# A change to a kernel

A Trainium2 kernel in Tile for eight cores. Each change is traced through the code before it is run; then its result is given, and at the end why.

## The inputs

From the reference program:

~~~python
kernel_name = 'mk_flamingo_gated_d1_seqx_r4_231fa4'
~~~

The reference program's inputs, by name, type and shape, before any split over the cores:

~~~text
x: bfloat16 [8, 512, 256]
ctx_1024: bfloat16 [8, 512, 256]
g_xattn: bfloat16 [1]
g_ffn: bfloat16 [1]
L0_xattn_Wq: bfloat16 [256, 256]
L0_xattn_Wkv: bfloat16 [256, 512]
L0_xattn_Wout: bfloat16 [256, 256]
L0_xattn_bout: bfloat16 [256]
L0_ffn_w_red: bfloat16 [256, 16]
L0_ffn_wg: bfloat16 [8, 16]
L0_ffn_w1: bfloat16 [8, 256, 1024]
L0_ffn_b1: bfloat16 [8, 1024]
L0_ffn_w2: bfloat16 [8, 1024, 256]
L0_ffn_b2: bfloat16 [8, 256]
~~~

## The kernel

This version passes the check below.

~~~python
import concourse.bass as bass
import concourse.tile as tile
from concourse import mybir
import concourse.bass_isa as bisa
from concourse.kernels.custom_comms.mesh import tile_mesh_allgather_device
F32 = mybir.dt.float32
BF = mybir.dt.bfloat16
F16 = mybir.dt.float16
I32 = mybir.dt.int32
ALU = mybir.AluOpType
ACTF = mybir.ActivationFunctionType
AX = mybir.AxisListType
ENG = mybir.EngineType
SAFE = 75.0
def input_shard_spec():
    b = (("core_a", "core_b", "hbm"), None, None)
    return {"x": b, "ctx_1024": b}
def kernel(tc, ins, outs):
    nc = tc.nc
    V, S, G, T = nc.vector, nc.scalar, nc.gpsimd, nc.tensor
    x_d = ins["x"].rearrange("o (j p) d -> p (o j) d", p=128)
    c_d = ins["ctx_1024"].rearrange("o (j p) d -> p (o j) d", p=128)
    from contextlib import ExitStack
    with ExitStack() as st:
        cst = st.enter_context(tc.tile_pool(name="cst", bufs=1))
        wk = st.enter_context(tc.tile_pool(name="wk", bufs=1))
        psx = st.enter_context(ExitStack())
        ps = psx.enter_context(tc.tile_pool(name="ps", bufs=2, space=bass.MemoryType.PSUM))
        def big(name, dt=F32, shape=(128, 2, 512)):
            return ps.tile(list(shape), dt, name=name, tag="big", bufs=2)
        def one(name, dt=F32, shape=(128, 512)):
            return ps.tile(list(shape), dt, name=name, tag="one", bufs=3)
        x_sb = cst.tile([128, 4, 256], BF, name="x_sb")
        c_sb = cst.tile([128, 4, 256], BF, name="c_sb")
        wkv = cst.tile([128, 2, 512], BF, name="wkv")
        wq = cst.tile([128, 2, 256], BF, name="wq")
        wo = cst.tile([128, 2, 256], BF, name="wo")
        wred = cst.tile([128, 2, 16], BF, name="wred")
        wg = cst.tile([8, 16], BF, name="wg")
        b1 = cst.tile([128, 1024], BF, name="b1")
        b2 = cst.tile([128, 256], BF, name="b2")
        bo = cst.tile([128, 256], BF, name="bo")
        gx = cst.tile([128, 2], BF, name="gx")
        w1 = cst.tile([128, 8, 2, 1024], BF, name="w1")
        w2 = cst.tile([128, 8, 8, 256], BF, name="w2")
        nc.sync.dma_start(out=x_sb[:], in_=x_d)
        nc.scalar.dma_start(out=c_sb[:], in_=c_d)
        nc.sync.dma_start(out=wq[:], in_=ins["L0_xattn_Wq"][:, :].rearrange("(k p) f -> p k f", p=128))
        nc.scalar.dma_start(out=wkv[:], in_=ins["L0_xattn_Wkv"][:, :].rearrange("(k p) f -> p k f", p=128))
        idb = cst.tile([128, 128], BF, name="idb")
        V.memset(idb[:], 1.0)
        G.affine_select(out=idb[:], in_=idb[:], pattern=[[-1, 128]], compare_op=ALU.is_equal, fill=0.0, base=0, channel_multiplier=1)
        mhalf = cst.tile([128, 4], F32, name="mhalf")
        V.memset(mhalf[:], -0.5)
        warm = wk.tile([128, 1], F32, name="warm")
        S.activation(warm[:], mhalf[:, 0:1], ACTF.Exp)
        hme = cst.tile([128, 8, 128], BF, name="hme")
        V.memset(hme[:], 1.0)
        G.affine_select(out=hme[:], in_=hme[:], pattern=[[-16, 8], [0, 128]], compare_op=ALU.is_ge, fill=0.0, base=0, channel_multiplier=1)
        G.affine_select(out=hme[:], in_=hme[:], pattern=[[16, 8], [0, 128]], compare_op=ALU.is_ge, fill=0.0, base=15, channel_multiplier=-1)
        vaug = cst.tile([128, 8, 16, 17], BF, name="vaug")
        V.memset(vaug[:, :, :, 16:17], 1.0)
        cT = cst.tile([128, 2, 512], BF, name="cT")
        xT = cst.tile([128, 2, 512], BF, name="xT")
        xn = cst.tile([128, 4, 256], BF, name="xn")
        kT = cst.tile([128, 2, 1024], BF, name="kT")
        qT = cst.tile([128, 2, 512], BF, name="qT")
        QE = cst.tile([128, 2, 8, 512], BF, name="QE", tag="r16")
        mv4 = wk.tile([128, 4, 2], F32, name="mv4")
        st4 = wk.tile([128, 4, 6], F32, name="st4")
        rs4 = wk.tile([128, 4], F32, name="rs4")
        def ln1(a, b):
            for j in range(a, b):
                V.bn_stats(out=st4[:, j], in_=x_sb[:, j])
            for j in range(a, b):
                V.bn_aggr(out=mv4[:, j], in_=st4[:, j])
            V.tensor_scalar(out=rs4[:, a:b], in0=mv4[:, a:b, 1], scalar1=1e-5, scalar2=None, op0=ALU.add)
            G.tensor_tensor(out=rs4[:, a:b], in0=rs4[:, a:b], in1=mhalf[:, a:b], op=ALU.pow)
            for j in range(a, b):
                V.tensor_scalar(out=xn[:, j], in0=x_sb[:, j], scalar1=mv4[:, j, 0:1], scalar2=rs4[:, j:j + 1], op0=ALU.subtract, op1=ALU.mult)
            n = 128 * (b - a)
            p = one("ptx", BF, (128, 2, n))
            for j in range(a, b):
                for k in range(2):
                    T.transpose(p[:, k, 128 * (j - a):128 * (j - a) + 128], xn[:, j, 128 * k:128 * k + 128], idb[:])
            V.tensor_copy(xT[:, :, 128 * a:128 * b], p[:])
        def proj(dst, w, col, src, eng):
            n = src.shape[-1]
            p = one("pp")
            for k in range(2):
                T.matmul(p[:, 0:n], lhsT=w[:, k, col:col + 128], rhs=src[:, k], start=k == 0, stop=k == 1)
            if eng is S:
                S.copy(dst, p[:, 0:n])
            else:
                V.tensor_copy(dst, p[:, 0:n])
        def vproj(src, base, half):
            p = one("pv")
            for jj in range(2):
                j = half * 2 + jj
                for k in range(2):
                    T.matmul(p[:, 256 * jj:256 * jj + 256], lhsT=src[:, k, 128 * j:128 * j + 128], rhs=wkv[:, k, 256:512],
                             start=jj == 0 and k == 0, stop=k == 1, skip_group_check=True)
            V.tensor_copy(vaug[:, base + 2 * half:base + 2 * half + 2, :, 0:16],
                          p[:].rearrange("p (a h d) -> p a h d", a=2, h=16))
        def expand(a, b):
            for hf in range(2):
                for t in range(a, b):
                    V.tensor_tensor(
                        out=QE[:, hf, :, 128 * t:128 * t + 128],
                        in0=qT[:, hf, 128 * t:128 * t + 128].unsqueeze(1).to_broadcast([128, 8, 128]),
                        in1=hme[:],
                        op=ALU.mult,
                    )
        pt = big("pt", BF, (128, 2, 512))
        for j in range(4):
            for k in range(2):
                T.transpose(pt[:, k, 128 * j:128 * j + 128], c_sb[:, j, 128 * k:128 * k + 128], idb[:])
        for k in range(2):
            S.copy(cT[:, k], pt[:, k])
        ln1(0, 1)
        for hf in range(2):
            proj(qT[:, hf, 0:128], wq, 128 * hf, xT[:, :, 0:128], V)
        for hf in range(2):
            proj(kT[:, hf, 0:512], wkv, 128 * hf, cT, S)
        expand(0, 1)
        vproj(cT, 0, 0)
        ln1(1, 4)
        vproj(cT, 0, 1)
        for hf in range(2):
            proj(kT[:, hf, 512:1024], wkv, 128 * hf, xT, V)
        vproj(xT, 4, 0)
        for hf in range(2):
            proj(qT[:, hf, 128:512], wq, 128 * hf, xT[:, :, 128:512], V)
        expand(1, 2)
        vproj(xT, 4, 1)
        expand(2, 4)
        G.memset(b1[:], 0.0)
        G.memset(b2[:], 0.0)
        nc.sync.dma_start(out=wred[:], in_=ins["L0_ffn_w_red"][:, :].rearrange("(k p) f -> p k f", p=128))
        nc.sync.dma_start(out=wg[:], in_=ins["L0_ffn_wg"][:, :])
        nc.sync.dma_start(out=gx[:, 0:1], in_=ins["g_xattn"][:].partition_broadcast(128))
        nc.sync.dma_start(out=gx[:, 1:2], in_=ins["g_ffn"][:].partition_broadcast(128))
        nc.sync.dma_start(out=bo[:], in_=ins["L0_xattn_bout"][:].partition_broadcast(128))
        nc.sync.dma_start(out=wo[:], in_=ins["L0_xattn_Wout"][:, :].rearrange("(k p) f -> p k f", p=128))
        nc.sync.dma_start(out=b1[0:8, :], in_=ins["L0_ffn_b1"][:, :])
        nc.sync.dma_start(out=b2[0:8, :], in_=ins["L0_ffn_b2"][:, :])
        for e in range(8):
            nc.sync.dma_start(out=w1[:, e], in_=ins["L0_ffn_w1"][e].rearrange("(k p) f -> p k f", p=128))
            nc.sync.dma_start(out=w2[:, e], in_=ins["L0_ffn_w2"][e].rearrange("(k p) f -> p k f", p=128))
        idf = cst.tile([128, 128], F32, name="idf")
        idh = cst.tile([128, 128], F16, name="idh")
        G.memset(idf[:], 1.0)
        G.affine_select(out=idf[:], in_=idf[:], pattern=[[-1, 128]], compare_op=ALU.is_equal, fill=0.0, base=0, channel_multiplier=1)
        V.tensor_copy(idh[:], idb[:])
        ones = cst.tile([128, 128], BF, name="ones")
        G.memset(ones[:], 1.0)
        ut = cst.tile([128, 128], BF, name="ut")
        G.affine_select(out=ut[:], in_=ones[:], pattern=[[1, 128]], compare_op=ALU.is_gt, fill=0.0, base=0, channel_multiplier=-1)
        iota = cst.tile([128, 384], F16, name="iota")
        G.iota(iota[:], pattern=[[1, 384]], base=0, channel_multiplier=0, allow_small_or_imprecise_dtypes=True)
        pid4 = cst.tile([128, 4], F32, name="pid4")
        G.iota(pid4[:], pattern=[[128, 4]], base=0, channel_multiplier=1, allow_small_or_imprecise_dtypes=True)
        io8 = cst.tile([128, 8], F32, name="io8")
        G.iota(io8[:], pattern=[[1, 8]], base=0, channel_multiplier=0, allow_small_or_imprecise_dtypes=True)
        ec = cst.tile([128, 8], F32, name="ec")
        G.memset(ec[:], 2.718281828459045)
        attn_slow = cst.tile([128, 4, 256], BF, name="attn_slow")
        G.memset(attn_slow[:], 0.0)
        sqq = wk.tile([128, 2, 512], BF, name="sqq")
        sqk = wk.tile([128, 2, 1024], BF, name="sqk")
        for hf in range(2):
            G.tensor_tensor(out=sqk[:, hf, 0:512], in0=kT[:, hf, 0:512], in1=kT[:, hf, 0:512], op=ALU.mult)
        for hf in range(2):
            G.tensor_tensor(out=sqk[:, hf, 512:1024], in0=kT[:, hf, 512:1024], in1=kT[:, hf, 512:1024], op=ALU.mult)
        for hf in range(2):
            G.tensor_tensor(out=sqq[:, hf, :], in0=qT[:, hf, :], in1=qT[:, hf, :], op=ALU.mult)
        def bound():
            pn = one("pn")
            n = 0
            for hf in range(2):
                for src, m in ((sqq, 4), (sqk, 8)):
                    for j in range(m):
                        c = (hf * 4 + j) * 8 if src is sqq else 64 + (hf * 8 + j) * 8
                        T.matmul(pn[:, c:c + 8], lhsT=src[:, hf, 128 * j:128 * j + 128], rhs=hme[:, :, 0], start=n == 0, stop=True, skip_group_check=True)
                        n += 1
            mx2 = wk.tile([128, 2], F32, name="mx2")
            V.reduce_max(out=mx2[:, 0:1], in_=pn[:, 0:64], axis=AX.X)
            V.reduce_max(out=mx2[:, 1:2], in_=pn[:, 64:192], axis=AX.X)
            mxa = wk.tile([128, 2], F32, name="mxa")
            G.partition_all_reduce(mxa[:], mx2[:], 128, bisa.ReduceOp.max)
            fl = wk.tile([128, 1], F32, name="fl")
            V.tensor_tensor(out=fl[:], in0=mxa[:, 0:1], in1=mxa[:, 1:2], op=ALU.mult)
            flag = wk.tile([128, 1], I32, name="flag")
            V.tensor_scalar(out=flag[:], in0=fl[:], scalar1=(SAFE * 4.0) ** 2, scalar2=None, op0=ALU.is_gt)
            return flag
        tg = wk.tile([128, 2], F32, name="tg")
        S.activation(tg[:], gx[:], ACTF.Tanh)
        xb = cst.tile([128, 4, 256], F32, name="xb")
        gc = cst.tile([128, 2, 9], F32, name="gc")
        wgo = cst.tile([128, 2, 2, 9], BF, name="wgo")
        base9 = cst.tile([128, 4, 9], F32, name="base9")
        def gating_weights():
            for j in range(4):
                V.scalar_tensor_tensor(out=xb[:, j], in0=bo[:], scalar=tg[:, 0:1], in1=x_sb[:, j], op0=ALU.mult, op1=ALU.add)
            pc = one("pc")
            for k in range(2):
                T.matmul(pc[:, 0:16], lhsT=ones[:], rhs=wred[:, k, :], start=k == 0, stop=k == 1)
            csum = wk.tile([128, 16], F32, name="csum")
            V.tensor_scalar(out=csum[:], in0=pc[:, 0:16], scalar1=1.0 / 256, scalar2=None, op0=ALU.mult)
            wrc = wk.tile([128, 2, 16], F32, name="wrc")
            for k in range(2):
                V.tensor_tensor(out=wrc[:, k], in0=wred[:, k], in1=csum[:], op=ALU.subtract)
            wgf = wk.tile([8, 16], F32, name="wgf")
            wsq = wk.tile([8, 16], F32, name="wsq")
            wss = wk.tile([8, 1], F32, name="wss")
            half8 = wk.tile([8, 1], F32, name="half8")
            V.memset(half8[:], 0.5)
            V.tensor_copy(wgf[:], wg[:])
            V.tensor_tensor(out=wsq[:], in0=wgf[:], in1=wgf[:], op=ALU.mult)
            V.reduce_sum(out=wss[:], in_=wsq[:], axis=AX.X)
            G.tensor_tensor(out=wss[:], in0=wss[:], in1=half8[:], op=ALU.pow)
            V.tensor_scalar(out=wss[:], in0=wss[:], scalar1=1e-4, scalar2=None, op0=ALU.max)
            V.reciprocal(out=wss[:], in_=wss[:])
            V.tensor_scalar(out=wgf[:], in0=wgf[:], scalar1=wss[:], scalar2=None, op0=ALU.mult)
            pw = one("pw")
            T.transpose(pw[0:16, 0:8], wgf[:], idf[0:8, 0:8])
            for k in range(2):
                T.transpose(pw[0:16, 128 + 128 * k:256 + 128 * k], wrc[:, k], idf[:])
            wgT = wk.tile([16, 384], F32, name="wgT")
            V.tensor_copy(wgT[:, 0:8], pw[0:16, 0:8])
            V.tensor_copy(wgT[:, 128:384], pw[0:16, 128:384])
            pg = one("pg")
            V.memset(gc[:, :, 8:9], 1.0 / 256)
            for k in range(2):
                T.matmul(pg[:, 8 * k:8 * k + 8], lhsT=wgT[:, 128 + 128 * k:256 + 128 * k], rhs=wgT[:, 0:8], start=k == 0, stop=True, skip_group_check=True)
            V.tensor_copy(gc[:, :, 0:8], pg[:, 0:16].rearrange("p (k e) -> p k e", k=2))
            pwo = one("pwo", BF, (128, 2, 256))
            for ko in range(2):
                for ki in range(2):
                    T.transpose(pwo[:, ko, 128 * ki:128 * ki + 128], wo[:, ki, 128 * ko:128 * ko + 128], idb[:])
            woT = wk.tile([128, 2, 256], F32, name="woT")
            V.tensor_copy(woT[:], pwo[:])
            pwg = one("pwg", F32, (128, 2, 9))
            for ki in range(2):
                for ko in range(2):
                    T.matmul(pwg[:, ki], lhsT=woT[:, ko, 128 * ki:128 * ki + 128], rhs=gc[:, ko], start=ki == 0 and ko == 0, stop=ko == 1, skip_group_check=True)
            wgo_f = wk.tile([128, 2, 9], F32, name="wgo_f")
            V.tensor_scalar(out=wgo_f[:], in0=pwg[:], scalar1=tg[:, 0:1], scalar2=None, op0=ALU.mult)
            V.tensor_copy(wgo[:, 0], wgo_f[:])
            V.tensor_tensor(out=wgo[:, 1], in0=wgo_f[:], in1=wgo[:, 0], op=ALU.subtract)
            for j in range(4):
                px = one("px", F32, (128, 2, 128))
                for k in range(2):
                    T.transpose(px[:, k], xb[:, j, 128 * k:128 * k + 128], idf[:])
                xf = wk.tile([128, 2, 128], F32, name="xf", tag="xf", bufs=2)
                V.tensor_copy(xf[:], px[:])
                pl = one("pl")
                for k in range(2):
                    T.matmul(pl[:, 0:9], lhsT=xf[:, k, :], rhs=gc[:, k, :], start=k == 0, stop=k == 1)
                V.tensor_copy(base9[:, j], pl[:, 0:9])
        x1 = cst.tile([128, 4, 256], F32, name="x1")
        xn2 = cst.tile([128, 4, 256], BF, name="xn2")
        ol = cst.tile([128, 4, 16], BF, name="ol")
        sc = cst.tile([128, 4], F32, name="sc")
        ohT = cst.tile([128, 512], BF, name="ohT")
        G.memset(ohT[:], 0.0)
        mis = ps.tile([128, 6, 8], F32, name="mis", tag="mis", bufs=1)
        XA = cst.tile([128, 2, 768], BF, name="XA")
        G.memset(XA[:, :, 384:768], 0.0)
        XB = cst.tile([128, 2, 256], BF, name="XB")
        G.memset(XB[:, :, 128:256], 0.0)
        XR = cst.tile([128, 8, 2, 512], BF, name="XR")
        why = "counts and prefix counts of the 512 local tokens, made by this program"
        def load_regs(src, engines, lo, hi):
            _, v = nc.values_load_multi_w_load_instructions(src, engines=engines, min_val=lo, max_val=hi, skip_runtime_bounds_check_because=why)
            return v
        pos = cst.tile([128, 4], F32, name="pos")
        def slots(p_, j, dst):
            junk = wk.tile([128, 8], F32, name="junk", tag="junk", bufs=2)
            V.scalar_tensor_tensor(out=junk[:], in0=p_, scalar=1.0, in1=ol[:, j, 0:8], op0=ALU.mult, op1=ALU.mult, accum_out=dst)
        def post(qt, po, flag):
            rc = wk.tile([128, 16, 1], F32, name="rc", tag="rc", bufs=2)
            V.reciprocal(out=rc[:], in_=po[:, :, 16:17])
            at = wk.tile([128, 256], BF, name="at", tag="at", bufs=2)
            V.tensor_tensor(out=at[:].rearrange("p (h d) -> p h d", h=16), in0=po[:, :, 0:16], in1=rc[:].to_broadcast([128, 16, 16]), op=ALU.mult)
            V.copy_predicated(at[:], flag[:].to_broadcast([128, 256]), attn_slow[:, qt, :])
            pa = one("pa", BF, (128, 2, 128))
            for k in range(2):
                T.transpose(pa[:, k, :], at[:, 128 * k:128 * k + 128], idb[:])
            aT = wk.tile([128, 2, 128], BF, name="aT", tag="aT", bufs=2)
            V.tensor_copy(aT[:], pa[:])
            pl = one("pl2")
            n = 0
            for k in range(2):
                for w in range(2):
                    T.matmul(pl[:, 0:9], lhsT=aT[:, k, :], rhs=wgo[:, w, k], start=n == 0, stop=n == 3)
                    n += 1
            pw2 = one("pw2")
            for k in range(2):
                T.matmul(pw2[:, 0:256], lhsT=aT[:, k, :], rhs=wo[:, k, :], start=k == 0, stop=k == 1)
            lg = wk.tile([128, 9], F32, name="lg", tag="lg", bufs=2)
            V.tensor_tensor(out=lg[:], in0=pl[:, 0:9], in1=base9[:, qt], op=ALU.add)
            m8 = wk.tile([128, 8], F32, name="m8", tag="m8", bufs=2)
            V.max(out=m8[:], in_=lg[:, 0:8])
            V.scalar_tensor_tensor(out=x1[:, qt], in0=pw2[:, 0:256], scalar=tg[:, 0:1], in1=xb[:, qt], op0=ALU.mult, op1=ALU.add)
            ix = wk.tile([128, 8], mybir.dt.uint32, name="ix", tag="ix", bufs=2)
            V.max_index(out=ix[:], in_max=m8[:], in_values=lg[:, 0:8])
            st6 = wk.tile([128, 6], F32, name="st6", tag="st6", bufs=2)
            V.bn_stats(out=st6[:], in_=x1[:, qt])
            ixf = wk.tile([128, 1], F32, name="ixf", tag="ixf", bufs=2)
            V.tensor_copy(ixf[:], ix[:, 0:1])
            mv = wk.tile([128, 2], F32, name="mv", tag="mv", bufs=2)
            V.bn_aggr(out=mv[:], in_=st6[:])
            V.tensor_scalar(out=ol[:, qt, 0:8], in0=io8[:], scalar1=ixf[:], scalar2=None, op0=ALU.is_equal)
            V.tensor_scalar(out=ol[:, qt, 8:16], in0=io8[:], scalar1=ixf[:], scalar2=None, op0=ALU.is_gt)
            rs = wk.tile([128, 1], F32, name="rs", tag="rs", bufs=2)
            V.tensor_scalar(out=rs[:], in0=mv[:, 1:2], scalar1=1e-5, scalar2=None, op0=ALU.add)
            G.tensor_tensor(out=rs[:], in0=rs[:], in1=mhalf[:, 0:1], op=ALU.pow)
            first = qt == 0
            if qt == 3:
                prt = one("prt", F32, (128, 3, 8))
                T.matmul(prt[:, 0], lhsT=ut[:], rhs=ol[:, qt, 0:8], start=True, stop=False, skip_group_check=True)
                T.matmul(prt[:, 0], lhsT=ones[:], rhs=ol[:, qt, 8:16], start=False, stop=True, skip_group_check=True)
                T.matmul(prt[:, 1:3].rearrange("p a e -> p (a e)"), lhsT=ones[:], rhs=ol[:, qt], start=False, stop=True, skip_group_check=True)
                pos3 = wk.tile([128, 1], F32, name="pos3")
                slots(prt[:, 0], 3, pos3[:])
            T.matmul(mis[:, 4:6].rearrange("p a e -> p (a e)"), lhsT=ones[:], rhs=ol[:, qt], start=first, stop=qt == 3, skip_group_check=True)
            if qt == 3:
                cnt = wk.tile([1, 24], I32, name="cnt")
                V.tensor_scalar(out=cnt[:, 0:8], in0=mis[0:1, 4, :], scalar1=1.0, scalar2=None, op0=ALU.max)
                V.tensor_copy(cnt[:, 8:16], prt[0:1, 2, :])
                V.tensor_copy(cnt[:, 16:24], mis[0:1, 5, :])
            V.tensor_scalar(out=xn2[:, qt], in0=x1[:, qt], scalar1=mv[:, 0:1], scalar2=rs[:], op0=ALU.subtract, op1=ALU.mult)
            regs = None
            if qt == 2:
                pA = one("pA", F32, (128, 4, 8))
                for j in range(3):
                    for i in range(3):
                        T.matmul(pA[:, j], lhsT=ones[:], rhs=ol[:, i, 8:16], start=j == 0 and i == 0, stop=False, skip_group_check=True)
                    for i in range(j):
                        T.matmul(pA[:, j], lhsT=ones[:], rhs=ol[:, i, 0:8], start=False, stop=False, skip_group_check=True)
                    T.matmul(pA[:, j], lhsT=ut[:], rhs=ol[:, j, 0:8], start=False, stop=True, skip_group_check=True)
                cA = wk.tile([1, 16], I32, name="cA")
                V.tensor_copy(cA[:], mis[0:1, 4:6].rearrange("p a e -> p (a e)"))
                posA = wk.tile([128, 3], F32, name="posA")
                permA = cst.tile([128, 3, 384], BF, name="permA")
                for j in range(3):
                    slots(pA[:, j], j, posA[:, j:j + 1])
                    V.tensor_scalar(out=permA[:, j], in0=iota[:], scalar1=posA[:, j:j + 1], scalar2=None, op0=ALU.is_equal)
                for k in range(2):
                    p = one("pgat")
                    for j in range(3):
                        T.matmul(p[:, 0:384], lhsT=xn2[:, j, 128 * k:128 * k + 128], rhs=permA[:, j], start=j == 0, stop=j == 2)
                    V.tensor_copy(XA[:, k, 0:384], p[:, 0:384])
                ra = load_regs(cA[0:1, :], (ENG.DVE,), 0, 384)
                for e in range(8):
                    V.tensor_copy(XR[:, e, :, 0:384], XA[:, :, bass.ds(ra[8 + e], 384)])
                regs = ra[0:8]
            if qt == 3:
                permB = wk.tile([128, 128], BF, name="permB")
                V.tensor_scalar(out=permB[:], in0=iota[:, 0:128], scalar1=pos3[:], scalar2=None, op0=ALU.is_equal)
                p = one("pgatB", F32, (128, 2, 128))
                for k in range(2):
                    T.matmul(p[:, k], lhsT=xn2[:, 3, 128 * k:128 * k + 128], rhs=permB[:], start=k == 0, stop=True, skip_group_check=True)
                V.tensor_copy(XB[:, :, 0:128], p[:])
                regs = cnt
            ld = wk.tile([128, 8], F32, name="ld", tag="ld", bufs=2)
            V.tensor_scalar(out=ld[:], in0=lg[:, 0:8], scalar1=m8[:, 0:1], scalar2=rs[:], op0=ALU.subtract, op1=ALU.mult)
            es = wk.tile([128, 8], F32, name="es", tag="es", bufs=2)
            G.tensor_tensor(out=es[:], in0=ec[:], in1=ld[:], op=ALU.pow)
            ss = wk.tile([128, 1], F32, name="ss", tag="ss", bufs=2)
            V.reduce_sum(out=ss[:], in_=es[:], axis=AX.X)
            V.reciprocal(out=ss[:], in_=ss[:])
            V.tensor_tensor(out=sc[:, qt:qt + 1], in0=ss[:], in1=tg[:, 1:2], op=ALU.mult)
            for j in range(4):
                T.matmul(mis[:, j], lhsT=ones[:], rhs=ol[:, qt, 8:16], start=False, stop=False, skip_group_check=True)
                if j > qt:
                    T.matmul(mis[:, j], lhsT=ones[:], rhs=ol[:, qt, 0:8], start=False, stop=False, skip_group_check=True)
            T.matmul(mis[:, qt], lhsT=ut[:], rhs=ol[:, qt, 0:8], start=False, stop=True, skip_group_check=True)
            pot = one("pot", BF, (8, 128))
            T.transpose(pot[:], ol[:, qt, 0:8], idb[:])
            V.tensor_copy(ohT[0:8, 128 * qt:128 * qt + 128], pot[:])
            return regs
        units = []
        for qt in range(4):
            kts = [0, 1, 2, 4, 3] if qt == 0 else [0, 4 + qt, 1, 2, 3] + [4 + i for i in range(qt)]
            for kt in kts:
                for hf in range(2):
                    units.append((qt, kt, hf, kt == kts[0] and hf == 0, kt == kts[-1] and hf == 1))
        prs, pos_ps = {}, {}
        flag = None
        offB = None
        cnt = None
        LAG = 2
        for u in range(len(units) + LAG):
            if u < len(units):
                qt, kt, hf, first, last = units[u]
                sp = big("sp", F32, (128, 8, 128))
                for q4 in range(2):
                    T.matmul(sp[:, 4 * q4:4 * q4 + 4, :], lhsT=kT[:, hf, 128 * kt:128 * kt + 128],
                             rhs=QE[:, hf, 4 * q4:4 * q4 + 4, 128 * qt:128 * qt + 128], start=True, stop=True)
                pr = prs[u] = wk.tile([128, 8, 128], BF, name="pr", tag="pr", bufs=5)
                S.activation(pr[:], sp[:], ACTF.Exp, scale=0.25)
                if kt == 4 + qt:
                    G.affine_select(out=pr[:], in_=pr[:], pattern=[[0, 8], [1, 128]], compare_op=ALU.is_ge, fill=0.0, base=0, channel_multiplier=-1)
                if u == len(units) - 1:
                    S.activation(warm[:], pr[:, 0, 0:1], ACTF.Gelu)
            v = u - LAG
            if v < 0:
                continue
            qt, kt, hf, first, last = units[v]
            if first:
                pos_ps[qt] = one("po", F32, (128, 16, 17))
            po = pos_ps[qt]
            pr = prs.pop(v)
            for h in range(8):
                T.matmul(po[:, 8 * hf + h, :], lhsT=pr[:, h, :], rhs=vaug[:, kt, 8 * hf + h, :], start=first and h == 0,
                         stop=last, skip_group_check=True)
            if v == 3:
                flag = bound()
            if v == 5:
                gating_weights()
            if last:
                if qt == 0:
                    flreg = nc.values_load(flag[0:1, 0:1], min_val=0, max_val=1)
                    slow_path(tc, flreg, QE, kT, vaug, attn_slow, idb, idf, wk, one, big)
                r = post(qt, po, flag)
                if qt == 2:
                    offB = r
                if qt == 3:
                    cnt = r
        stB = load_regs(cnt[0:1, 8:16], (ENG.DVE,), 0, 128)
        cn = load_regs(cnt[0:1, 0:8], (ENG.PE, ENG.Activation, ENG.DVE), 1, 512)
        tr = [T.shape_register(e) for e in range(8)]
        tb = [T.shape_register(8 + e) for e in range(8)]
        ar = [S.shape_register(e) for e in range(8)]
        vr = [V.shape_register(e) for e in range(8)]
        for e in range(8):
            V.tensor_copy(XR[:, e, :, bass.ds(offB[e], 128)], XB[:, :, bass.ds(stB[e], 128)])
        for h4 in range(0, 8, 4):
            T.move_shape(tr[h4:h4 + 4], [[(1, cn[e])] for e in range(h4, h4 + 4)])
            T.move_shape(tb[h4:h4 + 4], [[(0, cn[e])] for e in range(h4, h4 + 4)])
            V.move_shape(vr[h4:h4 + 4], [[(1, cn[e])] for e in range(h4, h4 + 4)])
            S.move_shape(ar[h4:h4 + 4], [[(1, cn[e]), (512, 2)] for e in range(h4, h4 + 4)])
        starts = load_regs(cnt[0:1, 16:24], (ENG.DVE,), 0, 512)
        YRs = [cst.tile([128, 2, 512], BF, name=f"YR{i}") for i in range(2)]
        for t in YRs:
            G.memset(t[:], 0.0)
        YT = cst.tile([128, 2, 1024], BF, name="YT")
        hTs, yps = {}, {}
        def up(e, f2):
            if f2 == 0:
                hTs[e] = wk.tile([128, 8, 512], BF, name="hT", tag="hT", bufs=2)
            hp = big("hp")
            for ff in range(2):
                ft = 2 * f2 + ff
                o = hp[:, ff, :].shape_from_register(tr[e])
                T.matmul(o, lhsT=b1[:, 128 * ft:128 * ft + 128], rhs=idb[:, e:e + 1].to_broadcast([128, 512]).shape_from_register(tb[e]), start=True, stop=False)
                for k in range(2):
                    T.matmul(o, lhsT=w1[:, e, k, 128 * ft:128 * ft + 128],
                             rhs=XR[:, e, k].shape_from_register(tr[e]), start=False, stop=k == 1)
            S.activation(hTs[e][:, 2 * f2:2 * f2 + 2, :].shape_from_register(ar[e]), hp[:].shape_from_register(ar[e]), ACTF.Gelu)
        def down(e, f2):
            d = f2 // 2
            if f2 % 2 == 0:
                yps[e, d] = one("yp")
            yp = yps[e, d]
            o = yp[:].shape_from_register(tr[e])
            for ft in range(4 * (f2 % 2), 4 * (f2 % 2) + 4):
                T.matmul(o, lhsT=w2[:, e, ft, 128 * d:128 * d + 128], rhs=hTs[e][:, ft, :].shape_from_register(tr[e]), start=ft == 0, stop=ft == 7)
            if f2 % 2:
                V.tensor_copy(YRs[e % 2][:, d].shape_from_register(vr[e]), yp[:].shape_from_register(vr[e]))
            if f2 == 3:
                V.tensor_copy(YT[:, :, bass.ds(starts[e], 512)], YRs[e % 2][:])
        for f2 in range(4):
            up(0, f2)
        for e in range(8):
            for f2 in range(4):
                if e < 7:
                    up(e + 1, f2)
                down(e, f2)
        permT = cst.tile([128, 4, 512], BF, name="permT")
        posh = wk.tile([128, 4], F16, name="posh")
        for j in range(4):
            slots(mis[:, j], j, pos[:, j:j + 1])
        V.tensor_copy(posh[:], pos[:])
        pb = one("pb")
        for j in range(4):
            T.matmul(pb[:, 128 * j:128 * j + 128], lhsT=posh[:, j:j + 1].to_broadcast([128, 128]), rhs=idh[:], start=j == 0, stop=True, skip_group_check=True)
        pbs = wk.tile([128, 512], F16, name="pbs")
        V.tensor_copy(pbs[:], pb[:])
        for s in range(4):
            V.tensor_scalar(out=permT[:, s], in0=pbs[:], scalar1=pid4[:, s:s + 1], scalar2=None, op0=ALU.is_equal)
        for j in range(4):
            p = one("pb2")
            T.matmul(p[:, 0:256], lhsT=ohT[:, 128 * j:128 * j + 128], rhs=b2[:], start=True, stop=True)
            V.scalar_tensor_tensor(out=x1[:, j], in0=p[:, 0:256], scalar=sc[:, j:j + 1], in1=x1[:, j], op0=ALU.mult, op1=ALU.add)
        Y = cst.tile([128, 4, 256], BF, name="Y")
        for s in range(4):
            p = big("pyt", BF, (128, 2, 128))
            for d in range(2):
                T.transpose(p[:, d, :], YT[:, d, 128 * s:128 * s + 128], idb[:])
            if s % 2:
                S.copy(Y[:, s].rearrange("p (a b) -> p a b", a=2), p[:])
            else:
                V.tensor_copy(Y[:, s].rearrange("p (a b) -> p a b", a=2), p[:])
        ob = cst.tile([128, 4, 256], BF, name="ob")
        for j in range(4):
            p = one("pz")
            for s in range(4):
                T.matmul(p[:, 0:256], lhsT=permT[:, s, 128 * j:128 * j + 128], rhs=Y[:, s], start=s == 0, stop=s == 3)
            V.scalar_tensor_tensor(out=ob[:, j], in0=p[:, 0:256], scalar=sc[:, j:j + 1], in1=x1[:, j], op0=ALU.mult, op1=ALU.add)
        every = cst.tile([128, 8, 1024], BF, name="every", tag="r16")
        tile_mesh_allgather_device(tc, every[:], ob[:].rearrange("p j d -> p (j d)"), "R p f -> S p R f", replica_groups=[list(range(8))])
        nc.sync.dma_start(out=outs[0].rearrange("r (j p) d -> p r j d", p=128), in_=every[:].rearrange("p r (j d) -> p r j d", j=4))
def slow_path(tc, flreg, QE, kT, vaug, attn_slow, idb, idf, wk, one, big):
    pass
~~~

## The check

Each version is built for the chip and then run in the instruction-level simulator with its race detector on. The run must end, and the outputs must be finite and agree with the reference within bounds. A version can fail by a data race, a semaphore race, a deadlock, NaN or inf, wrong values, a read of memory that it has not written, or a refusal by the build. The simulator fills memory that was never written with NaN and refuses most reads of bytes that still belong to an earlier tile. Tile gives a tile its slot at its first write; tiles of one tag take their slots in the order in which the code first writes them, while other ready work may be reordered; a deadlock over slots is found when the kernel is built.

## Change 1, to the kernel above

~~~diff
--- before.py
+++ after.py
@@ -278,11 +278,13 @@
         def slots(p_, j, dst):
             junk = wk.tile([128, 8], F32, name="junk", tag="junk", bufs=2)
             V.scalar_tensor_tensor(out=junk[:], in0=p_, scalar=1.0, in1=ol[:, j, 0:8], op0=ALU.mult, op1=ALU.mult, accum_out=dst)
-        def post(qt, po, flag):
+        def post_a(qt, po):
             rc = wk.tile([128, 16, 1], F32, name="rc", tag="rc", bufs=2)
             V.reciprocal(out=rc[:], in_=po[:, :, 16:17])
             at = wk.tile([128, 256], BF, name="at", tag="at", bufs=2)
             V.tensor_tensor(out=at[:].rearrange("p (h d) -> p h d", h=16), in0=po[:, :, 0:16], in1=rc[:].to_broadcast([128, 16, 16]), op=ALU.mult)
+            return at
+        def post_b(qt, at):
             V.copy_predicated(at[:], flag[:].to_broadcast([128, 256]), attn_slow[:, qt, :])
             pa = one("pa", BF, (128, 2, 128))
             for k in range(2):
@@ -387,7 +389,7 @@
             for kt in kts:
                 for hf in range(2):
                     units.append((qt, kt, hf, kt == kts[0] and hf == 0, kt == kts[-1] and hf == 1))
-        prs, pos_ps = {}, {}
+        prs, pos_ps, ats = {}, {}, {}
         flag = None
         offB = None
         cnt = None
@@ -421,10 +423,13 @@
             if v == 5:
                 gating_weights()
             if last:
-                if qt == 0:
-                    flreg = nc.values_load(flag[0:1, 0:1], min_val=0, max_val=1)
-                    slow_path(tc, flreg, QE, kT, vaug, attn_slow, idb, idf, wk, one, big)
-                r = post(qt, po, flag)
+                ats[qt] = post_a(qt, po)
+            if v == 18:
+                flreg = nc.values_load(flag[0:1, 0:1], min_val=0, max_val=1)
+                slow_path(tc, flreg, QE, kT, vaug, attn_slow, idb, wk, one, big)
+                post_b(0, ats[0])
+            if last and qt > 0:
+                r = post_b(qt, ats[qt])
                 if qt == 2:
                     offB = r
                 if qt == 3:
@@ -513,5 +518,37 @@
         every = cst.tile([128, 8, 1024], BF, name="every", tag="r16")
         tile_mesh_allgather_device(tc, every[:], ob[:].rearrange("p j d -> p (j d)"), "R p f -> S p R f", replica_groups=[list(range(8))])
         nc.sync.dma_start(out=outs[0].rearrange("r (j p) d -> p r j d", p=128), in_=every[:].rearrange("p r (j d) -> p r j d", j=4))
-def slow_path(tc, flreg, QE, kT, vaug, attn_slow, idb, idf, wk, one, big):
-    pass
+def slow_path(tc, flreg, QE, kT, vaug, attn_slow, idb, wk, one, big):
+    nc = tc.nc
+    V, S, G, T = nc.vector, nc.scalar, nc.gpsimd, nc.tensor
+    q_flat = QE[:].rearrange("p a h t -> p (a h t)")
+    o_flat = attn_slow[:].rearrange("p q d -> p (q d)")
+    with tc.If(flreg, preferred_fallthrough_block=False):
+        s = wk.tile([128, 2048], F32, name="slow_s", tag="hT", bufs=2)
+        w = wk.tile([128, 4096], BF, name="slow_w", tag="hT", bufs=2)
+        small = wk.tile([128, 4], F32, name="slow_m")
+        mask, p, pT = w[:, 0:896], w[:, 1024:2048], w[:, 2048:3072]
+        G.memset(mask, 0.0)
+        G.affine_select(out=mask, in_=mask, pattern=[[-1, 896]], compare_op=ALU.is_ge, fill=-1e30, base=384, channel_multiplier=1)
+        for hf in range(2):
+            with tc.For_i(0, 8) as hh:
+                with tc.For_i(0, 4) as qt:
+                    sp = big("slow_sp")
+                    for half in range(2):
+                        T.matmul(sp[:, half], lhsT=q_flat[:, bass.ds(hf * 4096 + hh * 512 + qt * 128, 128)],
+                                 rhs=kT[:, hf, 512 * half:512 * half + 512], start=True, stop=True)
+                    V.tensor_scalar(out=s[:, 0:512], in0=sp[:, 0], scalar1=0.25, scalar2=None, op0=ALU.mult)
+                    V.scalar_tensor_tensor(out=s[:, 512:1024], in0=sp[:, 1], scalar=0.25, in1=w[:, bass.ds(384 - qt * 128, 512)], op0=ALU.mult, op1=ALU.add)
+                    V.reduce_max(out=small[:, 0:1], in_=s[:, 0:1024], axis=AX.X)
+                    V.tensor_scalar(out=small[:, 1:2], in0=small[:, 0:1], scalar1=-1.0, scalar2=None, op0=ALU.mult)
+                    S.activation(p, s[:, 0:1024], ACTF.Exp, bias=small[:, 1:2], accum_out=small[:, 2:3])
+                    V.reciprocal(out=small[:, 3:4], in_=small[:, 2:3])
+                    pt = one("slow_pt", BF, (128, 1024))
+                    for kt in range(8):
+                        T.transpose(pt[:, 128 * kt:128 * kt + 128], w[:, 1024 + 128 * kt:1152 + 128 * kt], idb[:])
+                    V.tensor_copy(pT, pt[:])
+                    po = one("slow_po")
+                    for kt in range(8):
+                        T.matmul(po[:, 0:16], lhsT=w[:, 2048 + 128 * kt:2176 + 128 * kt],
+                                 rhs=vaug[:, kt].rearrange("p h d -> p (h d)")[:, bass.ds(hf * 136 + hh * 17, 16)], start=kt == 0, stop=kt == 7)
+                    V.tensor_scalar(out=o_flat[:, bass.ds(hf * 128 + hh * 16 + qt * 256, 16)], in0=po[:, 0:16], scalar1=small[:, 3:4], scalar2=None, op0=ALU.mult)
~~~

### Trace

1. Hunks in order.
- Hunk 1 cuts `post` into `post_a(qt, po)` (normalise `po` into `at`) and `post_b(qt, at)` (predicated copy and the rest). It touches tags `rc`, `at`, and the name `flag`.
- Hunk 2 adds the dictionary `ats`.
- Hunk 3 calls `post_a` at every `last`, runs `values_load`, `slow_path` and `post_b(0, ats[0])` at `v == 18`, and runs `post_b` for `qt > 0` at `last`.
- Hunk 4 gives `slow_path` a body under `tc.If`: tag `hT` (`slow_s`, `slow_w`), a new 16-byte tile `slow_m`, tags `big` and `one`, reads of `QE`, `kT`, `vaug`, and writes of `attn_slow`. The parameter `idf` is dropped at call and definition alike.

2. Which unit is 18? qt 0 has 5 key tiles, so units 0..9. qt 1 has 6, so 10..21. qt 2 has 7, so 22..35, and qt 3 has 8, so 36..51. Unit 18 is qt 1, index 8 of 12, kt = 3, hf = 0, so `last` is false. The order of calls is post_a(0) at v = 9, post_b(0) at 18, post_a(1) and post_b(1) at 21, then 35 and 51. Each `post_b` runs once and in qt order.

3. Does `post_b` see the right `flag`? It is a local of `kernel`, set by `flag = bound()` at v = 3, and the nested function looks it up when called. At v = 18 it is the tile. The `flag` inside `bound` is a different local. The old parameter goes away without leaving a `None`.

4. Is `ats[0]` overwritten between v = 9 and v = 18? Tag `at` has 2 slots. The next `at` is first written at v = 21, into the other slot, and the one after that at 35, after the last read of `ats[0]`. `rc` is consumed within `post_a`. The bytes survive.

5. Is the order in `mis` kept? `start=first` with qt = 0 occurs at v = 18 on `mis[:, 4:6]`, clearing the flags of that bank. The later `start=False` matmuls, and those of qt 1 from v = 21, follow it on the TensorE queue; the Trainium skill's tensor engine page has matmuls start and complete in program order. No other tile shares the bank, since `mis` has its own tag. Nothing reads `ol[:, 0]`, `x1[:, 0]`, `sc` or `ohT` before v = 18; `posA` and `pA` come at v = 35.

6. Can the three `one` slots lock up? At v = 18 `po` of qt 1 holds one. `post_b(0)` takes `pa`, released by the `aT` copy, then `pl2` (released at `lg`), `pw2` (released at `x1`) and `pot`. At most two are live beside `po`, and their readers do not need `po` of qt 1 to finish. In the slow path `slow_pt` and `slow_po` occupy the other two slots; `slow_pt` is released after its copy to `pT`. Three suffice.

7. The `big` slots: with u = 20, `sp` of units 19 and 20 are each released by an Exp issued earlier in the code. `pr` has 5 slots with units 19 and 20 pending, so neither Exp is blocked. `slow_sp` then gets a slot. Banks total 2*2 + 3 + 1 = 8, unchanged. `slow_pt` is 1024 bf16 = 2048 bytes, one bank; `slow_po` is one bank; `slow_sp` is two, one matmul half per bank.

8. SBUF space. `slow_s` is 2048 * 4 = 8192 bytes, `slow_w` 4096 * 2 = 8192, and `hT` 8 * 512 * 2 = 8192: the tag does not grow. `slow_m` adds 32 bytes padded. Large printed tiles:
- `w1`, `w2`: 65536; `XR`, `r16`, `hT`: 49152.
- `vaug`, `hme`, `wkv`: 8448; seven 2048-byte tiles: 14336; `b1`, `wq`, `wo`: 4096.
- `cT`, `xT`, `qT`, `kT`: 10240; `xb`, `x1`: 8192; `XA`, `XB`: 4096.
- `permA`, `permT`, both `YR`, `YT`: 14592; `pr`: 10240; `sqq`, `sqk`, `woT`: 8192.

These make 197120. Mid-sized tiles (identities, `iota`, `bo`, `b2`, `ohT`, `wgT`, `xf`, `pbs`, `aT`, `at`, `permB`) add 11264, and the padded small ones about 2784. That is 211168, or 211200 with `slow_m`, against about 208 KiB. The allgather's own tiles are not printed; of what is printed, about 1600 bytes remain.

9. Are the slow path indices right? `q_flat` offset hf*4096 + hh*512 + qt*128: first 0, middle (hf 0, hh 4, qt 2) 2304, last 4096 + 3584 + 384 = 8064, ending at 8192. `vaug` flat rows have 272 elements; the last start is 136 + 119 = 255, ending at 271. `o_flat` last is 128 + 112 + 768 = 1008, ending at 1024. All lie within.

10. Is the mask causal? It keeps 0 where 384 + p - col >= 0. With slice start 384 - 128*qt, column j passes when j <= 128*qt + p. For qt = 0 the slice is 384..896, and for qt = 3 it is 0..512, exactly the 896 written columns. It is added to `sp[:, 1]`, the x keys, which are kT columns 512..1024. Blocked entries become about -1e30 and their Exp is 0. Subtracting the row maximum and dividing by `accum_out` gives softmax.

11. Are all bytes read on that path written first? `s[:, 0:1024]`, `p` at 1024..2048 and `pT` at 2048..3072 are written in each trip before use; `mask` is written before the loops. `kT`, `vaug` and `QE` are filled in the prologue by `proj`, `vproj` and `expand`, and the `r16` successor `every` comes at the end. Columns 896..1024 and 3072..4096 of `w` are never read. If the branch is skipped, `attn_slow` still holds `G.memset(attn_slow[:], 0.0)`, so `copy_predicated` reads written memory either way.

12. Operand legality: GpSimd touches only SBUF (`mask`). Each VectorE op has at most one PSUM tensor (`sp[:, 1]` with `w`), as the PSUM page requires. PSUM is read by `tensor_scalar` and never written by VectorE here. bf16 lands in PSUM only by transposes of unit step and even count. `accum_out` is fp32, and all operands start at partition 0.

13. Cross-trip hazards: `s`, `w` and `small` are single tiles reused over trips. Default `For_i` has a full back-edge barrier, and semaphores are generated. `slow_s` and `slow_m` get their slots inside the first inner loop and are used again in the hf = 1 loop; the slots were free beforehand, and the first `hT` of `up(0, 0)` is written far later in the code. How the builder treats a slot taken in a nested block, `preferred_fallthrough_block`, or a register offset on `lhsT` is not printed, and the Trainium skill does not say.

14. Weighing: no printed line shows a race, a slot cycle or a wrong index. The riskiest new access is `copy_predicated` of `attn_slow` after a branch that may or may not write it; the earlier memset and the tracked dependency close it. The remaining doubt is a builder refusal around the nested loops in the `If`. The forecast is a pass.

Verdict before the run: it passes the check (chance of passing: 81 in 100).

### Result

The version deadlocked.

~~~text
concourse.bass_interp.DeadlockException: Deadlock detected!
Tile every_2181 (needed by I-2184, InstRemoteDMABroadcastHostgenTriggerAnt from custom_comms/mesh.py::135) is waiting for a slot of tag 'r16' of pool 'cst' (bufs=1); all of that tag's slots are held by QE_138.
Tile slow_pt_761 (needed by I-720, BassTileConditionalBlock from kernel.py::526) is waiting for a slot of tag 'one' of pool 'ps' (bufs=3); only 1 of that tag's slots is held (by po_592), but this control-flow block can't start until as many are free as its body uses.
If the tiles on a line above must be live at the same time, raise bufs= for their tag or give some of them another tag.
Core 0, ins I-834, InstCopyPredicated from kernel.py::288 deadlocked waiting for instruction I-780, InstTensorScalarPtr from kernel.py::554 to complete in instruction I-834
Core 0, ins I-834, InstCopyPredicated from kernel.py::288 deadlocked waiting for instruction I-833, InstTensorScalarPtr from kernel.py::554 to complete in instruction I-834
Core 0, ins I-836, InstMatmult from kernel.py::291 deadlocked waiting for instruction I-834, InstCopyPredicated from kernel.py::288 to complete in instruction I-836
Core 0, ins I-836, InstMatmult from kernel.py::291 deadlocked waiting for instruction I-825, InstMatmult from kernel.py::552 to start in instruction I-836
Core 0, ins I-836, InstMatmult from kernel.py::291 deadlocked waiting for instruction I-772, InstMatmult from kernel.py::552 to start in instruction I-836
Core 0, ins I-837, InstMatmult from kernel.py::291 deadlocked waiting for instruction I-834, InstCopyPredicated from kernel.py::288 to complete in instruction I-837
Core 0, ins I-837, InstMatmult from kernel.py::291 deadlocked waiting for instruction I-836, InstMatmult from kernel.py::291 to start in instruction I-837
Core 0, ins I-839, InstTensorCopy from kernel.py::293 deadlocked waiting for instruction I-836, Ins
~~~

## Trying a fix

The message says that the conditional block I-720 needs slots of tag 'one' for slow_pt_761; one of three is held, by po_592, and the block needs all of its slots before it starts. The call at v == 18 lies inside qt 1, units 10 to 21, so its po stays live and two slots remain. The Python loop over hf writes out the body twice: slow_pt and slow_po make four tiles, which likely take all three slots. po is freed only by post_a(1) at v = 21, behind post_b(0), whose I-834 waits for the block's writes I-780 and I-833. QE_138 held against every_2181 is a consequence. The lines `po = one("slow_po")` and the call at v == 18 set it off. PSUM is full, so the body must use two slots; bank 0 of `sp`, already consumed, can take the product. The message ends cut.

~~~diff
--- before.py
+++ after.py
@@ -548,5 +548,5 @@
                         T.transpose(pt[:, 128 * kt:128 * kt + 128], w[:, 1024 + 128 * kt:1152 + 128 * kt], idb[:])
                     V.tensor_copy(pT, pt[:])
-                    po = one("slow_po")
+                    po = sp[:, 0]
                     for kt in range(8):
                         T.matmul(po[:, 0:16], lhsT=w[:, 2048 + 128 * kt:2176 + 128 * kt],
~~~

The block now holds only two tiles of tag 'one', both slow_pt, and two slots are free beside po. Tag 'big' still has two slow_sp, and both slots come free after the Exp of units 19 and 20. The product overwrites sp[:, 0] only after `s` was read from it, through p and pT; its first matmul has start set. The risk is that blocks count slots in another way, or that a second fault in the nested loops was hidden. Chance of passing: 83 in 100.

The patched version passed the check.

The run confirms that two slots of tag `one` are enough at `v == 18`; it was not a run on a chip. The patch cures the fault, keeps the later call and gives up only the early release of `sp`. "behind post_b(0)" is call order, not a dependency: `at` has a second slot. No printed line shows that the run took the `tc.If` branch, so the pass shows that the slots suffice but not that the product in `sp[:, 0]` comes out right. The unrolled count was a guess at the builder's rule.

## Why change 1 failed

The deciding rule comes from the message: a control-flow block starts only when as many slots are free as its body uses. Before the change `slow_path` was `pass`, so no block claimed any slot. Whether the builder counts the four tiles of the old body or caps the need at three is not printed; either exceeds the two free ones.

`post_b(0, ats[0])` is not what keeps `po` of qt 1 held, since `post_a(1, po)` needs nothing from it. What likely keeps the slot held is tag `big`. The block also takes `big("slow_sp")`, and `sp` of unit 21, qt 1's last, is written later under the same tag. Tag order puts it behind the block, while `po` is released only after unit 21's matmuls and `post_a(1, po)`. The block waits for `po`, and `po` waits for the block.

The patched version still takes `slow_sp` from `big`, so unit 21 still stands behind the block. It passes because the block no longer needs the slot that `po` holds.

On a chip. The build stops while the instructions are being ordered, so no program exists and nothing reaches a chip.

The trace in hindsight. Step 6 went wrong: "`slow_pt` and `slow_po` occupy the other two slots" and "Three suffice." It counted tiles live at one moment, as in straight-line code, and only one pass of hf. `tc.If` makes the body one scheduling unit, so its demand has to be met at its start.

Step 7's "`slow_sp` then gets a slot" is right, and the patched version still relies on it. But the step asked only whether the Exps of units 19 and 20 were free to run, not whether unit 21 stands behind `slow_sp` in the tag. Step 2 had already placed unit 18 before qt 1's last unit, which showed `po` still open.

Step 13 came near with "a slot taken in a nested block", but left it as unknown. Step 14's "no printed line shows a race, a slot cycle or a wrong index" is therefore false as to the slot cycle: the two calls of `one` under `for hf in range(2)`, `bufs=3` and the open `po` were all printed, though the builder's exact way of counting was not.

To carry over. When a `tc.If` body that allocates tiles is placed while other tiles of its tags are live, compare the slots its body may need per tag with those free at its start, taking the tiles of the unrolled body as an upper bound. If they may not suffice, check whether the tile holding a slot can be released without work queued behind the block.
